# A change to a kernel

A Trainium2 kernel in raw Bass. Each change is traced through the code before it is run; then its result is given, and at the end why.

## The inputs

From the reference program:

~~~python
kernel_name = 'mk_recurrent_d1_jaxref_r4_c70a21'
~~~

The reference program's inputs, by name, type and shape:

~~~text
L0_attn_x: float32 [4, 1024, 256]
L0_attn_W_q: float32 [256, 256]
L0_attn_W_k: float32 [256, 256]
L0_attn_W_v: float32 [256, 256]
L0_attn_W_o: float32 [256, 256]
L0_ffn_wqkv: float32 [2, 256, 1536]
L0_ffn_q_scale: float32 [2, 64]
L0_ffn_k_scale: float32 [2, 64]
L0_ffn_wo: float32 [2, 512, 256]
L0_ffn_ln_g: float32 [2, 256]
L0_ffn_ln_b: float32 [2, 256]
L0_ffn_w1: float32 [2, 256, 1364]
L0_ffn_b1: float32 [2, 1364]
L0_ffn_w2: float32 [2, 682, 256]
L0_ffn_b2: float32 [2, 256]
~~~

## The kernel

This version passes the check below. Parts that the changes do not touch are left out, as marked.

~~~python
import numpy as np
import concourse.bass as bass
from concourse import mybir
from contextlib import ExitStack
F32 = mybir.dt.float32
F32R = mybir.dt.float32r
BF16 = mybir.dt.bfloat16
ALU = mybir.AluOpType
ACT = mybir.ActivationFunctionType
AX = mybir.AxisListType
P = 128
D = 256
KD = D // P
BATCH, SEQ = 4, 1024
TOK = BATCH * SEQ
TILES = TOK // P
TPB = SEQ // P
SUP = 4
SUPERS = TILES // SUP
ST_ROWS = BATCH * (SEQ + 1)
CH, CD = 16, 16
GH = 4
CG = CH // GH
# ... lines 24 to 30 left out
LAYERS = 2
# ... lines 32 to 35 left out
HC = 6
# ... lines 37 to 42 left out
ONE = 1
# ... lines 44 to 51 left out
def stack_transfers(K, QKP, VA, n, u):
    qs, ks, vin, _, _ = K.stacks
    parts = QKP[n].rearrange("(z h d) c s -> z c d h s", z=2, h=GH)
    out = []
    for r, (a, k) in enumerate(PAIRS):
# ... lines 57 to 64 stand in the diff
        mine = []
        def sem(name):
            mine.append(c.enter_context(nc.semaphore(name)))
            return mine[-1]
        wst, whi, wlo = (t[:, :, 0:768] for t in W.weights)
        xin = sb("p1_xin", [P, 2, SUP, D], F32)
        stt = sb("p1_stt", [P, 2, SUP, 6], F32)
        mv = sb("p1_mv", [P, 2, SUP, 2], F32)
        ve = sb("p1_ve", [P, 2, SUP], F32)
        rstd = sb("p1_rstd", [P, 2, SUP], F32)
        xn = sb("p1_xn", [P, 2, SUP, D], F32)
        thi = sb("p1_thi", [P, 2, KD, SUP * P], F32R)
        tlo = sb("p1_tlo", [P, 2, KD, SUP * P], F32R)
        parts = sb("p1_parts", [P, CG, 3, SUP * P], BF16)
        rest = sb("p1_rest", [P, CG, SUP * P], F32)
        vst = sb("p1_vst", [P, 2, CG, SUP, GH * CD], F32)
        pT = ps("p1_pT", [P, KD, 512], F32)
# ... lines 82 to 88 stand in the diff
        xn_stored, part_stored, v_stored = K.stored
        t_ready, t_hi, t_lo = sem("p1_t_ready"), sem("p1_t_hi"), sem("p1_t_lo")
        q_ready, part0, rest_ready, part1, part2 = (
            sem("p1_q_ready"), sem("p1_part0"), sem("p1_rest_ready"), sem("p1_part1"), sem("p1_part2"))
        v_ready, v_copied = sem("p1_v_ready"), sem("p1_v_copied")
        x_t = x.rearrange("(s n p) d -> s p n d", n=SUP, p=P)
        va_t = VA.rearrange("b g p (f n) c -> b f p g n c", f=2)
        block = c.enter_context(nc.Block())
        def steps(e, first, step):
            first()
            for s in range(SUPERS):
                step(s, s % 2, s // 2, s == SUPERS - 1)
        @block.sync
        def _(sp):
# ... lines 103 to 109 stand in the diff
            def store_xn(s, j, it):
                sp.wait_ge(xn_ready, ONE + s + 1)
                row = s * SUP * P + it + 1
                sp.dma_start(X[bass.ds(row, SUP * P), :].rearrange("(n p) d -> p n d", p=P),
                             xn[:, j]).then_inc(xn_stored[j], 16)
            def rest_of(s, j, it):
                for g in range(CG):
                    sp.wait_ge(part2, ONE + CG + s * CG + g + 1)
                    sp.dma_start(QKP[it * CG + g, :, :, j * 512:(j + 1) * 512],
                                 parts[:, g]).then_inc(part_stored[g], 16)
                    if g == 1 and s + 1 < SUPERS:
                        rows_of(s + 1, 1 - j)
                sp.wait_ge(v_copied, ONE + 2 + s * 2 + 2)
                sp.dma_start(va_t[it, j], vst[:, j]).then_inc(v_stored[j], 16)
            def first_group(turn):
                if turn == 0:
                    sp.wait_ge(part_stored[0], ONE + 2 * 16)
                    for i in range(2):
                        sp.wait_ge(v_stored[i], ONE + 16)
                share = -(-LOADS // FIRST_TURNS)
                for transfer in stack_transfers(K, QKP, VA, 0, 0)[turn * share:(turn + 1) * share]:
# ... lines 131 to 138 stand in the diff
                    first_group(s - FIRST_AT)
            steps(sp, lambda: rows_of(0, 0), step)
            for j in range(2):
                sp.wait_ge(xn_stored[j], ONE + 16 * SUPERS // 2)
            sp.wait_ge(K.zeroed, 32)
        @block.gpsimd
        def _(pool):
# ... lines 146 to 153 left out
            pool.sem_inc(part2, CG)
            def rstd_of(s, j):
                pool.wait_ge(mv_ready, ONE + (s + 1) * SUP)
                pool.sem_inc(K.passed, 1)
                pool.tensor_scalar(ve[:, j], mv[:, j, :, 1], 1e-5, None, ALU.add).then_inc(ve_ready, 1)
                pool.wait_ge(ve_ready, ONE + s + 1)
                pool.tensor_tensor(rstd[:, j], ve[:, j], K.mhalf[:, 0:SUP], ALU.pow).then_inc(rstd_ready, 1)
            def step(s, j, it, final):
                for g in range(CG):
                    pool.wait_ge(part1, ONE + s * CG + g + 1)
                    pool.tensor_tensor(parts[:, g, 2], rest[:, g], parts[:, g, 1],
# ... lines 165 to 170 stand in the diff
                pool.wait_ge(masked, ONE + 6)
                pool.affine_select(out=K.later[:, 512 - P:512], in_=K.later[:, 512 - P:512], compare_op=ALU.is_ge,
                                   fill=NEG, base=0, pattern=[[-1, P]], channel_multiplier=1).then_inc(masked, 1)
# ... lines 174 to 183 left out
                                       base=0, pattern=[[1, P]], channel_multiplier=-1).then_inc(masked, 1)
            def first():
                rstd_of(0, 0)
# ... lines 187 to 194 stand in the diff
            act.wait_ge(w_loaded, ONE + 32)
            act.activation(whi[:, :, :], wst[:, :, :], ACT.Copy).then_inc(w_hi, 1)
# ... lines 197 to 212 stand in the diff
            start_at_one(dve, mine + K.stacks[4] + K.stored + K.att_stored)
# ... lines 214 to 222 stand in the diff
                    dve.bn_aggr(mv[:, j, n], stt[:, j, n]).then_inc(mv_ready, 1)
            def normalise(s, j, it):
# ... lines 225 to 231 stand in the diff
                dve.wait_ge(t_hi, ONE + s + 1)
                dve.tensor_tensor(tlo[:, j], pT[:, :, :], thi[:, j].bitcast(F32), ALU.subtract).then_inc(t_lo, 1)
            def first():
                moments(0, 0, 0)
                normalise(0, 0, 0)
                dve.wait_ge(w_hi, ONE + 1)
                dve.tensor_tensor(wlo[:, :, :], wst[:, :, :], whi[:, :, :].bitcast(F32), ALU.subtract).then_inc(w_split, 1)
# ... lines 239 to 247 stand in the diff
                    dve.tensor_tensor(rest[:, g], pQ[:, g], parts[:, g, 0], ALU.subtract).then_inc(rest_ready, 1)
                    if g == CG - 2 and s + 2 < SUPERS:
# ... lines 250 to 261 stand in the diff
            def transposes(s, j):
                if s == 0:
                    pe.wait_ge(K.made, 6)
                pe.wait_ge(xn_ready, ONE + s + 1)
                pe.wait_ge(t_lo, ONE + s)
                for k in range(KD):
                    for n in range(SUP):
                        ins = pe.transpose(pT[:, k, n * P:(n + 1) * P], xn[:, j, n, k * P:(k + 1) * P], K.ident[:, :])
                ins.then_inc(t_ready, 1)
            def first():
                transposes(0, 0)
                pe.wait_ge(w_split, ONE + 1)
            def step(s, j, it, final):
                pe.wait_ge(t_lo, ONE + s + 1)
                for g in range(CG):
                    pe.wait_ge(rest_ready, ONE + s * CG + g + 1)
                    ws = slice(g * P, (g + 1) * P)
                    terms = [(w, t, k) for k in range(KD) for w, t in ((whi, thi), (whi, tlo), (wlo, thi))]
                    for i, (w, t, k) in enumerate(terms):
                        ins = pe.matmul(pQ[:, g], w[:, k, ws], t[:, j, k], start=i == 0, stop=i == len(terms) - 1)
                    ins.then_inc(q_ready, 1)
                    if g == CG - 2 and not final:
                        transposes(s + 1, 1 - j)
                for n in range(SUP):
                    v, o = n // 2, n % 2
                    if o == 0:
                        pe.wait_ge(v_copied, ONE + s * 2 + v + 1)
# ... lines 289 to 292 left out
                    if o == 1:
                        ins.then_inc(v_ready, 1)
            steps(pe, first, step)
def phase_causal(nc, K, W, X, QKP, VA, AO, wqkv):
    ITERS = BATCH * CG
    RING = 3
    MAXJOBS = [(h, i, ch) for i in range(TPB - 1, -1, -1) for h in range(GH) for ch in range(1 + i // 4)]
    NJ = len(MAXJOBS)
    PER = [6, 3, 6, 3, 6, 4, 5, 3, 3, 0, 0, 0]
    EARLY = {9: (0, 4), 10: (4, 6), 11: (6, 9)}
    PLACES = [(2, 3), (2, 6), (2, 3), (0, 1), (2, 4), (0, 3), (2, 3), (1, 7), (3, 8), (3, 3), (5, 5), (2, 6)]
    NEARLY = max(end for _, end in EARLY.values())
# ... lines 305 to 334 left out
        half, j = STEPS[k]
        q0 = max(half * HALF, j * P)
        return q0, (half + 1) * HALF - q0
    with ExitStack() as c:
        sb = lambda n, s, d: c.enter_context(nc.sbuf_tensor(n, s, d))
        ps = lambda n, s, d: c.enter_context(nc.psum_tensor(n, s, d))
        mine = []
        def sem(name):
            mine.append(c.enter_context(nc.semaphore(name)))
            return mine[-1]
# ... lines 345 to 358 left out
        ones = sem("ca_ones")
        shifted = [sem(f"ca_shifted{i}") for i in range(SLOTS)]
        ring_full, ring_free = sem("ca_ring_full"), sem("ca_ring_free")
        min_done, hi_done, split_done = sem("ca_min_done"), sem("ca_hi_done"), sem("ca_split_done")
        s_ready, p_ready, pv_done = sem("ca_s_ready"), sem("ca_p_ready"), sem("ca_pv_done")
# ... lines 364 to 369 stand in the diff
            first()
            for n in range(ITERS):
                step(n, n % SLOTS, n // SLOTS, n > 0, min(ITERS - 1 - n, 2))
        @block.gpsimd
        def _(pool):
# ... lines 375 to 380 left out
            def spread(u, it):
                pool.wait_ge(loaded[u % SLOTS], ONE + (it + 1 + u // SLOTS) * LOADS * 16)
                pool.sem_inc(K.passed, 1)
# ... lines 384 to 386 left out
            def step(n, u, it, started, more):
                for i, k in enumerate(DIAGONAL):
# ... lines 389 to 392 left out
                    for pair in range(2):
                        p = pr[:, k % 2, pair, :, 0:P]
                        pool.wait_ge(p_ready, ONE + 2 + n * 2 * NSTEP + 2 * k + pair + 1)
                        pool.sem_inc(K.passed, 1)
# ... lines 397 to 400 left out
        def _(sp):
            def load(n, u):
                xn_stored, part_stored, v_stored = K.stored
                sp.wait_ge(part_stored[n % CG], ONE + (n // CG + 1) * 2 * 16)
                for i in range(2):
                    sp.wait_ge(v_stored[i], ONE + (n // CG + 1) * 16)
                for transfer in stack_transfers(K, QKP, VA, n, u):
                    sp.dma_start(*transfer).then_inc(loaded[u], 16)
            def place_shift(u, jobs):
                sp.wait_ge(ring_free, ONE + RING + jobs)
                for part in range(2):
                    sp.dma_start(qs[SHIFT_ROW + part:SHIFT_ROW + part + 1, u, :, :],
                                 shift[part * GH:(part + 1) * GH, :]).then_inc(shifted[u], 16)
            def store(n, half, jobs):
                sp.wait_ge(ring_free, ONE + RING + jobs)
                sp.dma_start(ao_t[n // CG, half, n % CG], att[:, half].rearrange("p t h d -> p t (h d)"))\
                  .then_inc(att_stored[half], 16)
            def first():
                for n in range(1, SLOTS):
# ... lines 420 to 426 stand in the diff
                    sp.wait_ge(s_ready, ONE + n * 2 * NSTEP)
                    load(n - 1 + SLOTS, (u - 1) % SLOTS)
                for job, kind, half in sum(at, []):
                    if kind == "out":
                        store(n - half, half, n * RJ + job + 1)
                    elif kind == "shift":
                        place_shift((u + 1) % SLOTS, n * RJ + job + 1)
            run(sp, first, step)
            store(ITERS - 1, 1, (ITERS - 1) * RJ + NJ + 3)
        @block.tensor
        def _(pe):
            def ring(job, n):
                pe.wait_ge(ring_free, ONE + n * RJ + job + 1)
                return pR[job % RING]
            def maxima(idx, n, u, job):
                h, i, ch = MAXJOBS[idx]
                k0 = ch * 512
                w = min((i + 1) * P - k0, 512)
                bank = ring(*job)
                pe.matmul(bank[:, 0:w], qs[0:SHIFT_ROW, u, h, i * P:(i + 1) * P],
                          ks[0:SHIFT_ROW, u, h, k0:k0 + w], start=True, stop=True).then_inc(ring_full, 1)
            def load_wait(u, it):
                pe.wait_ge(loaded[u % SLOTS], ONE + (it + 1 + u // SLOTS) * LOADS * 16)
            def turn_shift(n, job):
                pe.wait_ge(split_done, ONE + n + 1)
                view = ring(*job)[0:2 * GH, :].bitcast(BF16)
                for i in range(TPB):
                    ins = pe.transpose(view[:, i * P:(i + 1) * P], nms[:, i].rearrange("p a h -> p (a h)"),
                                       K.identb[:, :])
                ins.then_inc(ring_full, 1)
# ... lines 457 to 482 left out
            def turn_out(n, half, job):
# ... lines 484 to 487 left out
                ins.then_inc(ring_full, 1)
            def first():
# ... lines 490 to 499 stand in the diff
                    for job, kind, which in jobs:
                        if kind == "max":
                            maxima(which, n + 1, (u + 1) % SLOTS, (job, n))
                        elif kind == "early":
                            if which == 0:
                                load_wait(u + 2, it)
                            maxima(which, n + 2, (u + 2) % SLOTS, (job, n))
                        elif kind == "shift":
                            turn_shift(n + 1, (job, n))
# ... lines 509 to 513 left out
                for k in range(NSTEP):
# ... lines 515 to 521 left out
                    elif started:
# ... lines 523 to 526 left out
            turn_out(ITERS - 1, 1, (NJ + 2, ITERS - 1))
        @block.scalar
        def _(act):
# ... lines 530 to 540 left out
                        copy_out(n, 0)
                        if 0 <= n - SPLIT_AT < 3:
                            qkv_high(act, W, 0, n - SPLIT_AT)
# ... lines 544 to 555 stand in the diff
                jb, n = job
                dve.wait_ge(ring_full, ONE + n * RJ + jb + 1)
                if ch * 512 + w == (i + 1) * P:
                    dve.sem_inc(K.passed, 1)
                    dve.tensor_tensor_reduce(masked[:, jb % RING, 0:w], pR[jb % RING][:, 0:w], later[:, 512 - w:512],
                                             -1.0, BIG, ALU.add, ALU.min, mx[:, i, h, ch:ch + 1])\
                       .then_inc(ring_free, 1)
                else:
                    dve.tensor_reduce(mx[:, i, h, ch:ch + 1], pR[jb % RING][:, 0:w], AX.X, ALU.max,
                                      negate=True).then_inc(ring_free, 1)
            def split(n, jobs_before):
                dve.wait_ge(ring_free, ONE + RING + jobs_before)
                dve.tensor_tensor(nm[:, :, :], mx[:, :, :, 0], mx[:, :, :, 1], ALU.min).then_inc(min_done, 1)
                dve.wait_ge(min_done, ONE + n + 1)
                dve.tensor_copy(nms[:, :, 0], nm[:, :, :]).then_inc(hi_done, 1)
                dve.wait_ge(hi_done, ONE + n + 1)
                dve.tensor_tensor(nms[:, :, 1], nm[:, :, :], nms[:, :, 0], ALU.subtract).then_inc(split_done, 1)
            def take_shift(job):
                jb, m = job
                dve.wait_ge(ring_full, ONE + m * RJ + jb + 1)
                dve.tensor_copy(shift[:, :], pR[jb % RING][0:2 * GH, :].bitcast(BF16)).then_inc(ring_free, 1)
            def take_out(n, half, job):
                jb, m = job
                dve.wait_ge(ring_full, ONE + m * RJ + jb + 1)
                v = pR[jb % RING][:, :].rearrange("p (t h c) -> p t h c", t=SUP, h=GH)
                dve.reciprocal(rec[:, half], v[:, :, :, CD]).then_inc(rec_done, 1)
                dve.wait_ge(rec_done, ONE + n * 2 + half + 1)
                dve.wait_ge(att_stored[half], ONE + n * 16)
                dve.tensor_tensor(att[:, half], v[:, :, :, 0:CD],
                                  rec[:, half, :, :, None].broadcast_to([P, SUP, GH, CD]),
                                  ALU.mult).then_inc(ring_free, 1)
            def first():
# ... lines 588 to 596 stand in the diff
                    if kind == "early":
                        take_max(which, (job, n))
                    elif kind == "max":
                        take_max(which, (job, n))
                        if which == NJ - 1:
                            split(n + 1, n * RJ + job + 1)
                    elif kind == "shift":
                        dve.wait_ge(shifted[u], ONE + (it + 1) * 2 * 16)
                        take_shift((job, n))
                    else:
                        take_out(n - which, which, (job, n))
            dve.sem_inc(ring_free, RING)
            run(dve, first, step)
            take_out(ITERS - 1, 1, (NJ + 2, ITERS - 1))
def load_row(sp, W, layer, X, w, j):
    r0 = stage_row(2 * layer, w)
    sp.dma_start(W.xt[:, j], X[bass.ds(r0, P), :]).then_inc(W.sems["x_loaded"][j], 16)
    sp.dma_start(W.hs[:, j], X[bass.ds(r0 - 1, P), P:D]).then_inc(W.sems["x_loaded"][j], 16)
def load_rows(sp, W, layer, X):
    for w in range(4):
        load_row(sp, W, layer, X, w, w)
# ... lines 618 to 622 left out
def qkv_high(act, W, layer, z):
    st, hi, _ = (t[:, :, z * INNER:(z + 1) * INNER] for t in W.weights)
    act.wait_ge(W.sems["qkv_loaded"][z], ONE + (layer + 1) * 16)
    act.activation(hi, st, ACT.Copy).then_inc(W.sems["w_hi"], 1)
def split_qkv(e, W, layer, z):
    st, hi, lo = (t[:, :, z * INNER:(z + 1) * INNER] for t in W.weights)
    e.wait_ge(W.sems["w_hi"], ONE + 4 * layer + z + 1)
    e.tensor_tensor(lo, st, hi.bitcast(F32), ALU.subtract).then_inc(W.sems["w_split"], 1)
# ... lines 631 to 638 left out
    half = slice(3 * P * part, (3, WHOLE)[part] * P)
# ... lines 640 to 642 left out
def phase_window(nc, K, W, F, layer, X, wqkv, wo, qk_scales, w1, ln_g, ln_b, b1):
# ... lines 644 to 648 left out
    S = W.sems
    g0 = layer * NW
# ... lines 651 to 657 left out
    def blocks(j):
# ... lines 659 to 668 left out
    with nc.Block() as block:
        @block.sync
        def _(sp):
            def load(w, j, it):
                load_row(sp, W, layer, X, w, j % 4)
            if layer:
                for i in range(2):
                    sp.wait_ge(F.sems["x2_stored"][i], ONE + layer * (SUPERS // 2) * 16)
# ... lines 677 to 688 left out
            def start_feed():
                HA = WHOLE * P
                sp.wait_ge(S["w_split"], ONE + 4 * layer + 4)
                sp.sem_inc(K.passed, 1)
                sp.wait_ge(F.sems["cleared"], ONE + 2 * layer + 1)
                sp.sem_inc(K.passed, 1)
# ... lines 695 to 703 left out
                sp.sem_inc(K.passed, 1)
# ... lines 705 to 864 left out
        def _(dve):
            def split(i, lo, st, hi):
                dve.wait_ge(S["w_hi"], ONE + 4 * layer + i + 1)
                dve.tensor_tensor(lo, st, hi.bitcast(F32), ALU.subtract).then_inc(S["w_split"], 1)
            def lo_of(w, j, it):
                dve.wait_ge(S["t_hi"], ONE + g0 + w + 1)
                dve.tensor_tensor(tlo[:, j % 2], pX[:, 3, 0:D].rearrange("p (k t) -> p k t", k=KD),
                                  thi[:, j % 2].bitcast(F32), ALU.subtract).then_inc(S["t_lo"], 1)
# ... lines 873 to 891 left out
            def maxima(w, j, it, hf):
                dve.wait_ge(S["s_ready"], ONE + 2 * (g0 + w) + hf + 1)
                dve.sem_inc(K.passed, 1)
                keys = len(blocks(j)) * P
                for n in range(4 * hf, 4 * hf + 4):
                    ins = dve.tensor_tensor_reduce(sm[:, n, 0:keys], pS[:, n // 2, n % 2, 0:keys], masks[:, j % 2, 0:keys],
                                                   -1.0, BIG, ALU.add, ALU.min, nmax[:, n:n + 1])
                ins.then_inc(S["max_ready"], 1)
            def normalise(w, j, it, hf):
                dve.wait_ge(S["exp_done"], ONE + 2 + 2 * (g0 + w) + hf + 1)
                dve.reciprocal(rsum[:, 4 * hf:4 * hf + 4], sums[:, 4 * hf:4 * hf + 4]).then_inc(S["rsum_ready"], 1)
                dve.wait_ge(S["rsum_ready"], ONE + 2 * (g0 + w) + hf + 1)
                keys = len(blocks(j)) * P
                for h in range(4 * hf, 4 * hf + 4):
                    ins = dve.tensor_scalar(pn[:, h, 0:keys], pe_[:, h, 0:keys], rsum[:, h:h + 1], None, ALU.mult)
                ins.then_inc(S["pn_ready"], 1)
# ... lines 908 to 1130 left out
def phase_feed(nc, K, W, F, layer, X, wqkv, w2, b2, AO, x, woc, out):
# ... lines 1132 to 1135 left out
     ahi, alo, xb, x2, pT, pH, pO) = F.tensors
    w1_st, w1_hi, w1_lo = W.weights
    S = F.sems
    g0 = layer * NS
# ... lines 1140 to 1160 left out
    with nc.Block() as block:
        @block.sync
        def _(sp):
# ... lines 1164 to 1173 left out
            def load_x(s, j):
                sp.dma_start(xr[:, j], X[bass.ds(row(2 * layer + 1, s), N), :].rearrange("(n p) d -> p n d", p=P))\
                  .then_inc(S["x_loaded"][j], 16)
# ... lines 1177 to 1208 left out
            if closing:
                sp.wait_ge(S["w_split"], ONE + 4 * layer + 4)
                sp.dma_start(wo_st, woc.rearrange("(k p) n -> p k n", p=P)).then_inc(O.wo_loaded, 16)
                for i in range(2):
                    sp.wait_ge(K.att_stored[i], ONE + BATCH * CG * 16)
# ... lines 1214 to 1240 left out
        def _(pool):
            pool.memset(w2_st[:, HC - 1], 0.0).then_inc(S["cleared"], 1)
            def rstd_of(s, j):
                pool.wait_ge(S["mv_ready"], ONE + (g0 + s + 1) * SUP)
                pool.sem_inc(K.passed, 1)
                pool.tensor_scalar(ve[:, j], mv[:, j, :, 1], 1e-5, None, ALU.add).then_inc(S["ve_ready"], 1)
                pool.wait_ge(S["ve_ready"], ONE + g0 + s + 1)
                pool.tensor_tensor(rstd[:, j], ve[:, j], K.mhalf[:, 0:SUP], ALU.pow).then_inc(S["rstd_ready"], 1)
            def add_b2(s, j, it):
                pool.wait_ge(S["x_loaded"][j], ONE + (layer * (NS // 2) + it + 1) * 16)
# ... lines 1251 to 1284 left out
        def _(act):
            def turned(s, j):
# ... lines 1287 to 1292 left out
                act.activation(thi[j][:, :, :], hf[:, :, :], ACT.Copy).then_inc(S["t_hi"], 1)
            def gelus(s, j, midway=lambda: None):
                for ch in range(HC):
                    if ch == HC // 2:
                        midway()
                    u = (g0 + s) * HC + ch
                    act.wait_ge(S["g_ready"], ONE + u + 1)
                    act.wait_ge(S["act_ready"], ONE + u + 1)
                    rows = slice(0, P) if ch < WHOLE else slice(GATE_ROW, GATE_ROW + TAIL)
                    act.activation(gl[rows, ch % 2], pH[rows, ch % 2, 1], ACT.Gelu, bias=b1g[rows, ch:ch + 1])\
# ... lines 1303 to 1308 stand in the diff
                act.wait_ge(O.turned, ONE + s + 1)
                for k in range(KD):
                    ins = act.activation(a_hi(s)[k], pT[:, k], ACT.Copy)
                ins.then_inc(O.hi, 1)
            def silus(s):
                act.wait_ge(S["x2_ready"], ONE + 2 + SUP * (g0 + s + 1))
                act.wait_ge(O.prod_ready, ONE + s * 2)
# ... lines 1316 to 1323 stand in the diff
                if within(s, 0) is not None:
                    gelus(s, j)
                if s == 1:
                    turned(s + 1, 1 - j)
                if not closing and s == L:
                    act.wait_ge(S["g_ready"], ONE + (g0 + NS) * HC)
                    for z in range(3):
                        qkv_high(act, W, layer + 1, z)
                if closing and s == 1:
                    act.wait_ge(O.wo_loaded, ONE + 16)
                    act.activation(O.wo_hi[:, :, :], wo_st, ACT.Copy).then_inc(O.wo_split, 1)
# ... lines 1335 to 1343 left out
            if closing:
                for n in range(SUP):
                    act.wait_ge(S["x2_ready"], ONE + 2 + SUP * (g0 + L) + n + 1)
                    act.activation(by_tile(gate[1], n), x2[:, L % 2, n], ACT.Silu).then_inc(O.gate_ready, 1)
        @block.vector
        def _(dve):
            def stats(s, j, it, half):
                dve.wait_ge(S["h_loaded"][j], ONE + (layer * (NS // 2) + it + 1) * 32)
                for n in range(2 * half, 2 * half + 2):
                    dve.bn_stats(stt[:, j, n], hh[:, j, n]).then_inc(S["stats"], 1)
            def means(s, j):
                dve.wait_ge(S["stats"], ONE + (g0 + s) * SUP + SUP)
                dve.sem_inc(K.passed, 1)
                for n in range(SUP):
                    dve.bn_aggr(mv[:, j, n], stt[:, j, n]).then_inc(S["mv_ready"], 1)
            def normalise(s, j, half):
                dve.wait_ge(S["rstd_ready"], ONE + g0 + s + 1)
                for n in range(2 * half, 2 * half + 2):
                    ins = dve.tensor_scalar(hn[j][:, n], hh[:, j, n], mv[:, j, n, 0:1], rstd[:, j, n:n + 1],
                                            ALU.subtract, ALU.mult)
                if half:
                    ins.then_inc(S["hn_ready"], 1)
            def lo_of(s, j):
                dve.wait_ge(S["t_hi"], ONE + g0 + s + 1)
                dve.tensor_tensor(tlo[j][:, :, :], hf[:, :, :], thi[j][:, :, :].bitcast(F32), ALU.subtract).then_inc(S["t_lo"], 1)
# ... lines 1369 to 1381 left out
            def tail_low(s, j):
                u = (g0 + s) * HC + WHOLE
                rows = slice(GATE_ROW, GATE_ROW + TAIL)
                dve.wait_ge(S["a_hi"], ONE + u + 1)
                dve.tensor_tensor(ahi[rows, j, WHOLE], af[rows, WHOLE % 2], ahi[rows, j, WHOLE].bitcast(F32),
                                  ALU.subtract).then_inc(S["tail_lo"], 1)
# ... lines 1388 to 1410 left out
            def residual(s, j, it):
                dve.wait_ge(S["xb_ready"], ONE + g0 + s + 1)
                if closing:
                    dve.wait_ge(O.gate_ready, ONE + max(s - 1, 0))
# ... lines 1415 to 1420 stand in the diff
                        tail_low(s + 1, 1 - j)
                    if not closing and s == L - 1 and n:
                        split_qkv(dve, W, layer + 1, n - 1)
# ... lines 1424 to 1432 left out
                    dve.tensor_tensor(x2[:, j, n], pO[:, n % 2, 0:D], xb[:, j, n], ALU.add).then_inc(S["x2_ready"], 1)
                if closing and s == L:
                    closing_tile(2)
                    closing_tile(3)
            def body(s, j, it):
                for ch in range(HC):
                    gated(s, j, ch)
                    if within(s, 2) is not None:
                        if ch < 2:
# ... lines 1442 to 1451 stand in the diff
                stats(1, 1, 0, half)
            means(1, 1)
            for half in range(2):
# ... lines 1455 to 1476 stand in the diff
                       .then_inc(O.wo_split, 1)
                if closing and s == NS:
# ... lines 1479 to 1482 left out
        def _(pe):
# ... lines 1484 to 1492 left out
            def up(s, j, midway=lambda: None):
                pe.wait_ge(S["t_lo"], ONE + g0 + s + 1)
                for ch in range(HC):
                    if ch == HC // 2:
                        midway()
                    u = (g0 + s) * HC + ch
# ... lines 1499 to 1516 left out
            def attend(s):
                pe.wait_ge(O.lo_ready, ONE + s + 1)
                if s == L - 1:
                    pe.wait_ge(S["act_ready"], ONE + 2 + (g0 + NS) * HC)
# ... lines 1521 to 1529 left out
            def down(s, j):
                for n in range(SUP):
# ... lines 1532 to 1540 left out
                    pe.wait_ge(S["tail_lo"], ONE + g0 + s + 1)
# ... lines 1542 to 1549 left out
            pe.wait_ge(S["w_split"], ONE + 4 * layer + 1)
            def midway():
                pe.wait_ge(S["w_split"], ONE + 4 * layer + 3)
                turn(1, 1)
            up(0, 0, midway)
            def step(s, j, it):
                if s > 1 and within(s, 1) is not None:
                    turn(s + 1, 1 - j)
                if within(s, 0) is not None:
                    up(s, j, lambda: turn_a(s - 2) if closing and s >= 2 else None)
                    if s == 1:
                        turn(s + 1, 1 - j)
                        pe.wait_ge(S["w_split"], ONE + 4 * layer + 4)
# ... lines 1563 to 1570 left out
def start_at_one(e, sems):
    for s in sems:
        for x in (s if isinstance(s, list) else [s]):
            e.sem_inc(x, ONE)
# ... lines 1575 to 1579 left out
    W.tensors = (
        sb("wo_st", [P, KI, D], F32), sb("wo_hi", [P, KI, D], F32R), sb("wo_lo", [P, KI, D], F32R),
        sb("scales", [P, 4, LD], F32), sb("tab", [P, TPB, 4, LD], F32),
        W.xt, W.hs,
        sb("thi", [P, 2, KD, P], F32R), sb("tlo", [P, 2, KD, P], F32R),
        sb("qk", [P, 2, 2 * INNER], F32), sb("sq", [P, 2 * INNER], F32),
# ... lines 1586 to 1596 left out
    F.b1a, F.b1g = sb("b1a", [P, HC], F32), sb("b1g", [P, HC], F32)
    F.lng, F.lnb = sb("lng", [P, KD], F32), sb("lnb", [P, KD], F32)
    F.stt, F.mv = sb("stt", [P, 2, SUP, 6], F32), sb("mv", [P, 2, SUP, 2], F32)
    F.ve, F.rstd = sb("ve", [P, 2, SUP], F32), sb("rstd", [P, 2, SUP], F32)
    F.hn, F.hf = sb("hn0", [P, SUP, D], F32), sb("hf", [P, KD, N], F32)
    F.thi, F.tlo = sb("thi0", [P, KD, N], F32R), sb("tlo0", [P, KD, N], F32R)
# ... lines 1603 to 1606 left out
    F.tensors = (
        sb("w2_st", [P, HC, D], F32), sb("w2_hi", [P, HC, D], F32R), sb("w2_lo", [P, HC, D], F32R),
        F.b1a, F.b1g, F.lng, F.lnb,
        sb("b2t", [P, D], F32), F.hh, sb("xr", [P, 2, SUP, D], F32),
        F.stt, F.mv, F.ve, F.rstd, [F.hn, sb("hn1", [P, SUP, D], F32)], F.hf,
        [F.thi, sb("thi1", [P, KD, N], F32R)], [F.tlo, sb("tlo1", [P, KD, N], F32R)], sb("gl", [P, 2, N], F32),
# ... lines 1613 to 1619 left out
def program(nc, x, wqk, wv, woc, wqkv, wo, qk_scales, ln_g, ln_b, w1, b1, w2, b2, tables, out):
    with ExitStack() as c:
        sb = lambda n, s, d: c.enter_context(nc.sbuf_tensor(n, s, d))
        X = nc.dram_tensor("X", [(2 * LAYERS + 1) * ST_ROWS, D], F32, kind="Internal").ap()
        QKP = nc.dram_tensor("QKP", [BATCH * CG, P, 3, SEQ], BF16, kind="Internal").ap()
        VA = nc.dram_tensor("VA", [BATCH, CG, P, TPB, GH * CD], F32, kind="Internal").ap()
        AO = nc.dram_tensor("AO", [TOK, D], F32, kind="Internal").ap()
        K = Named()
        K.passed = c.enter_context(nc.semaphore("passed"))
        K.ident = sb("ident", [P, P], F32)
        K.identb = sb("identb", [P, P], BF16)
        K.mhalf = sb("mhalf", [P, 2 * LH], F32)
        K.zeros = sb("zeros", [(2 * LAYERS + 1) * BATCH, D], F32)
        K.masks = sb("masks", [P, 2, 2 * P], F32)
        K.base = sb("base", [P, TPB, 4, LD], F32)
# ... lines 1635 to 1651 left out
        K.starts = [(x, ONE) for sems in (WS, FS) for v in sems.values() for x in (v if isinstance(v, list) else [v])]
# ... lines 1653 to 1655 left out
        K.made = c.enter_context(nc.semaphore("made"))
        K.zeroed = c.enter_context(nc.semaphore("zeroed"))
        K.tables = tables
        W, F = Named(), Named()
        W.weights = (sb("big_st", [P, KD, 2 * HC * P], F32), sb("big_hi", [P, KD, 2 * HC * P], F32R),
                     sb("big_lo", [P, KD, 2 * HC * P], F32R))
        W.sems, F.sems, F.closing = WS, FS, OS
        W.xt, W.hs, W.x1 = sb("w_xt", [P, 4, D], F32), sb("w_hs", [P, 4, P], F32), sb("w_x1", [P, 2, D], F32)
        F.hh, F.x2 = sb("f_hh", [P, 2, SUP, D], F32), sb("f_x2", [P, 2, SUP, D], F32)
        K.att = sb("ca_att", [P, 2, SUP, GH, CD], F32)
        K.att_stored = [c.enter_context(nc.semaphore(f"ca_att_stored{i}")) for i in range(2)]
        with ExitStack() as c1:
            K.stacks = (c1.enter_context(nc.sbuf_tensor("ca_qs", [SROWS, SLOTS, GH, SEQ], BF16)),
                        c1.enter_context(nc.sbuf_tensor("ca_ks", [SROWS, SLOTS, GH, SEQ], BF16)),
                        c1.enter_context(nc.sbuf_tensor("ca_vin", [P, SLOTS, TPB, GH * CD], F32)),
                        c1.enter_context(nc.sbuf_tensor("ca_va", [P, SLOTS, TPB, GH * VW], F32)),
                        [c1.enter_context(nc.semaphore(f"ca_loaded{i}")) for i in range(SLOTS)])
            K.later = c1.enter_context(nc.sbuf_tensor("ca_later", [P, 512], F32))
# ... lines 1674 to 1680 stand in the diff
            with ExitStack() as cl:
                shared_tensors(nc, cl, F)
                with ExitStack() as cw:
                    window_tensors(nc, cw, W)
                    phase_window(nc, K, W, F, layer, X, wqkv, wo, qk_scales, w1, ln_g, ln_b, b1)
                with ExitStack() as cf:
                    feed_tensors(nc, cf, F)
                    phase_feed(nc, K, W, F, layer, X, wqkv, w2, b2, AO, x, woc, out)
def rotary_tables():
    f = np.float32
    half = np.arange(0, LD, 2, dtype=f)
# ... lines 1692 to 1724 left out
~~~

## The check

Each version is built for the chip and then run in the instruction-level simulator with its race detector on. The run must end, and the outputs must be finite and agree with the reference within bounds. A version can fail by a data race, a semaphore race, a deadlock, NaN or inf, wrong values, a read of memory that it has not written, or a refusal by the build. The simulator fills memory that was never written with NaN and refuses most reads of bytes that still belong to an earlier tile.

## Change 1, to the kernel above

~~~diff
--- before.py
+++ after.py
@@ -57,8 +57,9 @@
         rows = slice(r * CD, (r + 1) * CD)
         out += [(qs[rows, u], parts[0, a]), (ks[rows, u], parts[1, k])]
     return out + [(vin[:, u], VA[n // CG, n % CG])]
-def phase_project(nc, K, W, x, X, QKP, VA, wqk, wv):
+def phase_project(nc, K, W, F, x, X, QKP, VA, wqk, wv):
     FIRST_AT, FIRST_TURNS = 2, 4
+    AHEAD = 6
     with ExitStack() as c:
         sb = lambda n, s, d: c.enter_context(nc.sbuf_tensor(n, s, d))
         ps = lambda n, s, d: c.enter_context(nc.psum_tensor(n, s, d))
@@ -82,7 +83,8 @@
         pQ = ps("p1_pQ", [P, 4, 512], F32)
         pV = ps("p1_pV", [P, 2, 2, D], F32)
         w_loaded, w_hi, w_split, masked = sem("p1_w_loaded"), sem("p1_w_hi"), sem("p1_w_split"), sem("p1_masked")
-        x_loaded = [sem(f"p1_x_loaded{i}") for i in range(2)]
+        x_loaded = [sem(f"p1_x_loaded{i}") for i in range(AHEAD)]
+        blocks = [xin[:, 0], xin[:, 1], F.hh[:, 0], F.hh[:, 1], F.x2[:, 0], F.x2[:, 1]]
         stats = sem("p1_stats")
         mv_ready, ve_ready, rstd_ready = sem("p1_mv_ready"), sem("p1_ve_ready"), sem("p1_rstd_ready")
         xn_ready = sem("p1_xn_ready")
@@ -103,7 +105,8 @@
             sp.dma_start(xin[:, 0], x_t[0]).then_inc(x_loaded[0], 16)
             sp.dma_start(wst[:, :, 0:512], wqk.rearrange("(k p) n -> p k n", p=P)).then_inc(w_loaded, 16)
             sp.dma_start(wst[:, :, 512:768], wv.rearrange("(k p) n -> p k n", p=P)).then_inc(w_loaded, 16)
-            sp.dma_start(xin[:, 1], x_t[1]).then_inc(x_loaded[1], 16)
+            for i in range(1, AHEAD):
+                sp.dma_start(blocks[i], x_t[i]).then_inc(x_loaded[i], 16)
             sp.dma_start(K.base[:, :, :, :], K.tables).then_inc(K.zeroed, 16)
             sp.wait_ge(K.made, 1)
             sp.dma_start(X.rearrange("(g r) d -> g r d", r=SEQ + 1)[:, 0, :], K.zeros[:, :]).then_inc(K.zeroed, 16)
@@ -131,8 +134,8 @@
                     sp.dma_start(*transfer).then_inc(K.stacks[4][0], 16)
             def rows_of(s, j):
                 store_xn(s, j, s // 2)
-                if s + 2 < SUPERS:
-                    sp.dma_start(xin[:, j], x_t[s + 2]).then_inc(x_loaded[j], 16)
+                if s + AHEAD < SUPERS:
+                    sp.dma_start(blocks[s], x_t[s + AHEAD]).then_inc(x_loaded[s], 16)
             def step(s, j, it, final):
                 rest_of(s, j, it)
                 if FIRST_AT <= s < FIRST_AT + FIRST_TURNS:
@@ -165,6 +168,8 @@
                                        ALU.subtract).then_inc(part2, 1)
                     if g == CG - 2 and s + 2 < SUPERS:
                         rstd_of(s + 2, j)
+                for t, n in K.starts[s::SUPERS]:
+                    pool.sem_inc(t, n)
             def causal_presets():
                 pool.memset(K.mx[:, :, :, :], BIG)
                 pool.memset(K.later[:, :], 0.0).then_inc(masked, 1)
@@ -187,8 +192,6 @@
                 rstd_of(1, 1)
                 window_masks()
                 causal_presets()
-                for t, n in K.starts:
-                    pool.sem_inc(t, n)
             steps(pool, first, step)
         @block.scalar
         def _(act):
@@ -197,16 +200,27 @@
             def hi_of(s, j):
                 act.wait_ge(t_ready, ONE + s + 1)
                 act.activation(thi[:, j], pT[:, :, :], ACT.Copy).then_inc(t_hi, 1)
+            def high(s, g):
+                act.wait_ge(q_ready, ONE + s * CG + g + 1)
+                act.wait_ge(part_stored[g], ONE + s * 16)
+                act.activation(parts[:, g, 0], pQ[:, g], ACT.Copy).then_inc(part0, 1)
+            def middle(s, g):
+                act.wait_ge(rest_ready, ONE + CG + s * CG + g + 1)
+                act.activation(parts[:, g, 1], rest[:, g], ACT.Copy).then_inc(part1, 1)
             def step(s, j, it, final):
                 for g in range(CG):
-                    u = s * CG + g
-                    act.wait_ge(q_ready, ONE + u + 1)
-                    act.wait_ge(part_stored[g], ONE + s * 16)
-                    act.activation(parts[:, g, 0], pQ[:, g], ACT.Copy).then_inc(part0, 1)
-                    act.wait_ge(rest_ready, ONE + CG + u + 1)
-                    act.activation(parts[:, g, 1], rest[:, g], ACT.Copy).then_inc(part1, 1)
+                    high(s, g)
+                    if g:
+                        middle(s, g - 1)
                     if g == CG - 2 and not final:
                         hi_of(s + 1, 1 - j)
+                middle(s, CG - 1)
+                for v in range(2):
+                    act.wait_ge(v_ready, ONE + s * 2 + v + 1)
+                    if v == 0:
+                        act.wait_ge(v_stored[j], ONE + it * 16)
+                    act.activation(vst[:, j, :, 2 * v:2 * v + 2],
+                                   pV[:, v].rearrange("p n (g c) -> p g n c", g=CG), ACT.Copy).then_inc(v_copied, 1)
             steps(act, lambda: hi_of(0, 0), step)
         @block.vector
         def _(dve):
@@ -214,9 +228,9 @@
             dve.sem_inc(rest_ready, CG)
             dve.sem_inc(v_copied, 2)
             def moments(s, j, it):
-                dve.wait_ge(x_loaded[j], ONE + (it + 1) * 16)
+                dve.wait_ge(x_loaded[s % AHEAD], ONE + (s // AHEAD + 1) * 16)
                 for n in range(SUP):
-                    dve.bn_stats(stt[:, j, n], xin[:, j, n]).then_inc(stats, 1)
+                    dve.bn_stats(stt[:, j, n], blocks[s % AHEAD][:, n]).then_inc(stats, 1)
                 dve.wait_ge(stats, ONE + s * SUP + SUP)
                 dve.sem_inc(K.passed, 1)
                 for n in range(SUP):
@@ -225,7 +239,7 @@
                 dve.wait_ge(xn_stored[j], ONE + it * 16)
                 dve.wait_ge(rstd_ready, ONE + s + 1)
                 for n in range(SUP):
-                    ins = dve.tensor_scalar(xn[:, j, n], xin[:, j, n], mv[:, j, n, 0:1], rstd[:, j, n:n + 1],
+                    ins = dve.tensor_scalar(xn[:, j, n], blocks[s % AHEAD][:, n], mv[:, j, n, 0:1], rstd[:, j, n:n + 1],
                                             ALU.subtract, ALU.mult)
                 ins.then_inc(xn_ready, 1)
             def lo_of(s, j):
@@ -239,9 +253,9 @@
                 lo_of(0, 0)
                 moments(1, 1, 0)
             def step(s, j, it, final):
+                if not final:
+                    normalise(s + 1, 1 - j, it + j)
                 for g in range(CG):
-                    if g == 1 and not final:
-                        normalise(s + 1, 1 - j, it + j)
                     u = s * CG + g
                     dve.wait_ge(part0, ONE + u + 1)
                     dve.wait_ge(part2, ONE + u + 1)
@@ -250,12 +264,6 @@
                         moments(s + 2, j, it + 1)
                     if g == CG - 2 and not final:
                         lo_of(s + 1, 1 - j)
-                for v in range(2):
-                    dve.wait_ge(v_ready, ONE + s * 2 + v + 1)
-                    if v == 0:
-                        dve.wait_ge(v_stored[j], ONE + it * 16)
-                    dve.tensor_copy(vst[:, j, :, 2 * v:2 * v + 2],
-                                    pV[:, v].rearrange("p n (g c) -> p g n c", g=CG)).then_inc(v_copied, 1)
             steps(dve, first, step)
         @block.tensor
         def _(pe):
@@ -364,6 +372,7 @@
         cut, va_preset, va_ready = sem("ca_cut"), sem("ca_va_preset"), sem("ca_va_ready")
         ot_copied, rec_done = sem("ca_ot_copied"), sem("ca_rec_done")
         att_stored = K.att_stored
+        by_dve = [ring_full, ring_free, min_done, hi_done, split_done, rec_done]
         ao_t = AO.rearrange("(b f t p) (g c) -> b f g p t c", b=BATCH, f=2, p=P, g=CG)
         block = c.enter_context(nc.Block())
         def run(e, first, step):
@@ -420,7 +429,7 @@
                     load(n, n)
                 load_rows(sp, W, 0, X)
                 load_qkv(sp, W, 0, wqkv)
-                place_shift(0, NJ + NEARLY + 1)
+                place_shift(0, NJ + 1)
             def step(n, u, it, started, more):
                 at, _ = plan(started, more)
                 if n and n - 1 + SLOTS < ITERS:
@@ -490,10 +499,10 @@
                 pe.wait_ge(loaded[0], ONE + LOADS * 16)
                 for idx in range(NJ):
                     maxima(idx, 0, 0, (idx, 0))
+                turn_shift(0, (NJ, 0))
                 load_wait(1, 0)
                 for idx in range(NEARLY):
-                    maxima(idx, 1, 1, (NJ + idx, 0))
-                turn_shift(0, (NJ + NEARLY, 0))
+                    maxima(idx, 1, 1, (NJ + 1 + idx, 0))
             def step(n, u, it, started, more):
                 at, _ = plan(started, more)
                 def do(jobs):
@@ -544,12 +553,13 @@
             def copy_out(n, half):
                 act.wait_ge(pv_done, ONE + n * NSTEP + (TPB // 2, NSTEP)[half])
                 act.activation(ot[:, half], pO[:, :], ACT.Copy).then_inc(ot_copied, 1)
+            start_at_one(act, [t for t in mine if t not in by_dve])
             act.sem_inc(p_ready, 2)
             run(act, lambda: None, step)
             copy_out(ITERS - 1, 1)
         @block.vector
         def _(dve):
-            start_at_one(dve, mine)
+            start_at_one(dve, by_dve)
             def take_max(idx, job):
                 h, i, ch = MAXJOBS[idx]
                 w = min((i + 1) * P - ch * 512, 512)
@@ -588,9 +598,9 @@
                 for idx in range(NJ):
                     take_max(idx, (idx, 0))
                 split(0, NJ)
+                take_shift((NJ, 0))
                 for idx in range(NEARLY):
-                    take_max(idx, (NJ + idx, 0))
-                take_shift((NJ + NEARLY, 0))
+                    take_max(idx, (NJ + 1 + idx, 0))
             def step(n, u, it, started, more):
                 at, _ = plan(started, more)
                 for job, kind, which in sum(at, []):
@@ -1303,6 +1313,9 @@
                        .then_inc(S["gelu_done"], 1)
                     act.wait_ge(S["act_ready"], ONE + 2 + u + 1)
                     act.activation(ahi[:, j, ch], af[:, ch % 2], ACT.Copy).then_inc(S["a_hi"], 1)
+                    if s == 0 and ch == 0:
+                        act.wait_ge(S["w_loaded"], ONE + (layer + 1) * 4 * 16)
+                        act.activation(w2_hi[:, :, :], w2_st[:, :, :], ACT.Copy).then_inc(S["w_hi"], 1)
                     if closing and ch == HC // 2 and s >= 2:
                         attended(s - 2)
             def attended(s):
@@ -1316,8 +1329,6 @@
                 act.activation(gate[0], x2[:, s % 2].rearrange("p (k n) d -> p k (n d)", k=KD), ACT.Silu)\
                    .then_inc(O.gate_ready, 1)
             gelus(0, 0, lambda: turned(1, 1))
-            act.wait_ge(S["w_loaded"], ONE + (layer + 1) * 4 * 16)
-            act.activation(w2_hi[:, :, :], w2_st[:, :, :], ACT.Copy).then_inc(S["w_hi"], 1)
             def step(s, j, it):
                 if s > 1 and within(s, 1) is not None:
                     turned(s + 1, 1 - j)
@@ -1415,6 +1426,8 @@
                 else:
                     dve.wait_ge(S["x2_stored"][j], ONE + (layer * (NS // 2) + it) * 16)
                 for n in range(SUP):
+                    if s == 0 and n == 2:
+                        lo_of(2, 0)
                     if n >= 2 and within(s, 3) is not None:
                         normalise(s + 3, 1 - j, n - 2)
                     if n == SUP - 1 and within(s, 1) is not None:
@@ -1442,10 +1455,11 @@
                             stats(s + 2, j, it + 1, ch)
                         elif ch == 2:
                             means(s + 2, j)
-                    if s == 1 and ch == 2:
-                        dve.wait_ge(S["w_hi"], ONE + 4 * layer + 4)
-                        dve.tensor_tensor(w2_lo[:, :, :], w2_st[:, :, :], w2_hi[:, :, :].bitcast(F32), ALU.subtract)\
-                           .then_inc(S["w_split"], 1)
+                    if s == 1 and ch == 0:
+                        tail_low(0, 0)
+                    elif s == 1 and ch == 1:
+                        for half in range(2):
+                            normalise(2, 0, half)
                     if closing and ch == WHOLE - 1 and s >= 2:
                         attended_lo(s - 2)
             for half in range(2):
@@ -1455,22 +1469,21 @@
                 normalise(1, 1, half)
             for ch in range(HC):
                 gated(0, 0, ch)
-                if ch == HC // 2:
+                if ch == 2:
+                    dve.wait_ge(S["w_hi"], ONE + 4 * layer + 4)
+                    dve.tensor_tensor(w2_lo[:, :, :], w2_st[:, :, :], w2_hi[:, :, :].bitcast(F32), ALU.subtract)\
+                       .then_inc(S["w_split"], 1)
+                elif ch == HC // 2:
                     lo_of(1, 1)
                 elif ch == WHOLE - 1:
                     for half in range(2):
                         stats(2, 0, 1, half)
                     means(2, 0)
-            tail_low(0, 0)
-            for half in range(2):
-                normalise(2, 0, half)
             def step(s, j, it):
                 if s > 1 and within(s, 1) is not None:
                     lo_of(s + 1, 1 - j)
                 if within(s, 0) is not None:
                     body(s, j, it)
-                if s == 1:
-                    lo_of(s + 1, 1 - j)
                 if closing and s == 1:
                     dve.wait_ge(O.wo_split, ONE + 1)
                     dve.tensor_tensor(O.wo_lo[:, :, :], wo_st, O.wo_hi[:, :, :].bitcast(F32), ALU.subtract)\
@@ -1674,7 +1687,7 @@
             K.mx = c1.enter_context(nc.sbuf_tensor("ca_mx", [P, TPB, GH, 2], F32))
             K.stored = [[c1.enter_context(nc.semaphore(f"p1_{n}{i}")) for i in range(k)]
                         for n, k in (("xn_stored", 2), ("part_stored", CG), ("v_stored", 2))]
-            phase_project(nc, K, W, x, X, QKP, VA, wqk, wv)
+            phase_project(nc, K, W, F, x, X, QKP, VA, wqk, wv)
             phase_causal(nc, K, W, X, QKP, VA, AO, wqkv)
         for layer in range(LAYERS):
             W.name, F.name = ("w_", "wb_")[layer], ("f_", "fb_")[layer]
~~~

### Trace

1. Hunks in order.
- Project: F parameter, AHEAD=6, six `x_loaded`, six `blocks` (xin, F.hh, F.x2 halves); `rows_of` refills `blocks[s]`; `K.starts` spread over pool steps.
- ACT: `high`/`middle` skewed by one group, and the V copy moves from DVE to ACT.
- DVE: `normalise` moves before g=0.
- Causal: shift job moves from NJ+NEARLY to NJ; semaphore starts divide between ACT and DVE.
- Feed: w2_hi at s=0, ch=0; w2_lo at s=0, ch=2; `tail_low(0,0)` and `normalise(2,0)` enter body(1); `lo_of(2,0)` enters residual(0), n=2.

2. Names and shapes. `F.hh` and `F.x2` are [P,2,SUP,D] F32, set in `program` before `phase_project`. Each half matches xin's [P,SUP,D] and `x_t[i]`. Neither is touched by other printed project lines, and DMA may write SBUF.

3. Refills. s=0 puts x_t[6] in blocks[0], s=1 puts x_t[7] in blocks[1]; s=2 gives 8<8, false. Could a refill overtake a reader? `rows_of` first calls `store_xn`, which waits `xn_ready, ONE + s + 1`, raised by the last normalise of block s. bn_stats of that block precede it through `stats`. Moments(6) waits `x_loaded[0]` ≥ ONE+32 and moments(5) `x_loaded[5]` ≥ ONE+16. Each semaphore has at most one DMA in flight. Closed.

4. `normalise(s+1)` before g=0. At s=0 it needs rstd of 1: moments(1) is in DVE `first`, rstd_of(1,1) in pool `first`. At s=3 it needs rstd of 4, from pool step 2 at g=2, which needs part1 of (2,2). ACT gives that in middle(2,2), after high(2,3). That needs q_ready of (2,3), for which PE waits rest_ready from step 1 and transposes(3), whose xn came at DVE step 2's start. No return to DVE step 3. At s=6 the chain is the same; s=7 is final.
xn slot at s=2: normalise(3,1,1) waits xn_stored[1] ≥ 17, issued by rows_of(1) within SP step 0. PE's read of xn for block 1 finished before lo_of(1), in DVE step 0. Slot free.

5. ACT skew. Step order is high0, high1, middle0, high2, middle1, hi_of, high3, middle2, middle3, V. Does DVE need a middle too early? rest(s,g) waits part2 ≥ ONE+u+1 with CG preset, so part2 of the previous step. rest(s,g) waits part0, which high gives first. lo_of after g=2 waits hi_of; hi_of needs PE transposes after q(s,2), which need t_lo of s. `middle` writes parts[...,1] after high(s,g) has waited part_stored[g]. rest[g] is rewritten only after part2, after both readers. The loop is acyclic.

6. V copy. Presets leave v_copied at 3. PE at s=0 waits 2 and 3; at s=1, v=0 it waits 4, one ACT copy. PE's first wait of 2 cannot be met without DVE's start and preset, and ACT's first increment follows PE's v_ready. So the increments stay ordered. pV[:,v] is 2*256*4 = 2048 bytes, one bank, read by ACT only between v_ready and v_copied. pT has 2 banks and pQ 4, separate. `vst` is guarded by `v_stored[j] ≥ ONE + it*16`; v=1 follows v=0 on ACT. SP waits v_copied ≥ ONE+2+2s+2, both copies. An ACT Copy from PSUM to fp32 SBUF is legal.

7. `K.starts[s::SUPERS]` over s=0..7 covers each entry once. The W and F semaphores are first incremented in causal's `load_rows` or after it, in a later Block. No printed project line uses one. Lines 1653-1655 are hidden.

8. Causal jobs. PE: NJ maxima, shift as job NJ, then NJ+1+idx. DVE has the same order, SP waits ring_free ≥ ONE+RING+NJ+1. Total stays NJ+NEARLY+1, so step 0's job numbers hold. PE's shift waits split_done ONE+1, which DVE reaches after NJ maxima with no need of a later job. Could maxima of slot 1 overwrite `mx` before split(0) reads it? min_done is waited inside split. `shift` is next written after `shifted[u]` is waited. SP writes qs SHIFT_ROW rows of slot 0 while PE reads rows 0:SHIFT_ROW of slot 1: disjoint.

9. Split starts. ring_full, ring_free, min_done, hi_done, split_done, rec_done remain with DVE, all in `mine`. The others start at ACT. Can producers run past a missing start? `shifted` waits need 33, both DMAs plus the start. s_ready could only run on through p_ready, which ACT starts and presets by 2. Pool's and PE's waits on cut, ones, va_preset are in omitted lines; the printed ones show no early satisfaction.

10. w2_hi at ch=0. ACT has done gelu(0) and a_hi(0), so DVE's gated(0) is complete. w_loaded needs 64 per layer; its issuing SP lines are left out. The write signals w_hi 4*layer+4. DVE waits on that after gated(2), needing only ACT's ch 0..2. Then gated(3), lo_of(1,1) needs turned(1,1), at ACT's midway before gelu(3); PE's midway wants w_split 3, already below this one. No cycle. Any earlier w_split counts are produced in omitted lines and cannot be judged.

11. `tail_low(0,0)` after gated(1,0). It reads af[:, WHOLE%2]. With `ch < WHOLE` and HC=6 the tail chunk is 5, parity 1. gated(1,0) uses parity 0; parity 1 is next written in gated(1,1), after the read. a_hi ≥ 6 is given before gelu(1,0), so no block. Is the adjacent read-then-write on DVE a hazard? It is write-after-read on one engine: the Trainium skill says ScalarE/VectorE queues are strict FIFO and that a VectorE op normally starts once the pipe empties; its stale case is a read after a write. gated's own waits are hidden. PE down(0) waits tail_lo before using ahi.

12. `normalise(2,0)` at ch=1. It waits rstd_ready g0+3 from means(2,0) at s=0, ch=4. stats(3,1) uses slot 1 of stt and hh, while this uses slot 0. hn[0] was last read by PE's transposes for s=0, in an earlier Block. PE turn(2) follows up(1), which needs only gated progress, so hn_ready arrives in time.

13. `lo_of(2,0)` at residual(0), n=2. It waits t_hi from turned(2), ACT after gelus(1), itself after PE turn(2), before down(0). PE down(0) n=2 wants an x2_ready that n=0 gave. up(2) waits t_lo afterwards. hf is rewritten by turned(3), needing hn_ready(3) from normalise(3, half 1) at n=3, after this lo_of. The tlo[0] reader up(0) is done. Once per layer, as before; t_lo order 0,1,2 holds.

14. Weighing. No printed line gives a cycle, an unguarded slot or a miscount. The riskiest new access is the V copy on ACT together with the af read beside gated(1,1); `pe.wait_ge(v_copied, ...)` closes the first and the parity placement after gated(1,0) the second. The remaining doubt lies in omitted waits (w_loaded issue, causal starts). The forecast is a pass.

Verdict before the run: it passes the check (chance of passing: 80 in 100).

### Result

The version failed with a data race.

~~~text
RaceCondition: Single-core race (core 0)
WRITE(f_af) without proper synchronization with prior op READ(f_af) which is DVE instruction #2654, but this WRITE is only synchronized with DVE instructions through #2651.
Prior Instruction I-17906 : DVE TensorTensor wait:S[f_a_hi]>=7 out=[dt.float32r@f_ahi_set+395776:[[6144, 42], [1, 512]]] in=[dt.float32@f_af_set+66048:[[1024, 42], [1, 512]], dt.float32@f_ahi_set+395776:[[6144, 42], [1, 512]]] op=AluOpType.subtract  update:S[f_tail_lo]++1
Current Instruction I-17909 : DVE TensorScalarPtr wait:S[f_a_lo]>=6 out=[dt.float32@f_af_set+512:[[1024, 128], [1, 512]]] in=[dt.float32@f_pH_set+1024:[[2048, 128], [1, 512]], dt.float32@f_b1a_set+1:[[6, 128], [1, 1]], dt.float32@f_gl_set+512:[[1024, 128], [1, 512]]] op0=AluOpType.add reverse0=False op1=AluOpType.mult reverse1=False apply_transpose=False is_tensor_scalar_addr=False is_scalar_tensor_tensor=True is_tensor_tensor_scan=False negate_second_output=False  update:S[f_act_ready]++1
~~~

## Trying a fix

The message pairs two DVE accesses to odd slot `af[:, 1]`. The prior READ, #2654, is `tail_low(0, 0)`: its wait `a_hi` >= 7 is ONE + 5 + 1 for chunk 5. The current WRITE, waiting `a_lo` >= 6, is `gated(1, 1)`. The change put `tail_low(0, 0)` after `gated(1, 0)`, directly before that write. The chain through ACT's `gelu_done` likely confirms DVE only through the `af` write of `gated(1, 0)`, matching #2651; before the change the read preceded it. Step 11 took queue order as enough.

A repair must show the read complete before the write. `tail_low` already raises `tail_lo`, so a DVE wait for ONE + g0 + 1 does so and keeps the new position. The other printed call, `tail_low(s + 1, 1 - j)`, likely precedes a whole even-chunk `gated`.

~~~diff
--- before.py
+++ after.py
@@ -1458,4 +1458,5 @@
                     if s == 1 and ch == 0:
                         tail_low(0, 0)
+                        dve.wait_ge(S["tail_lo"], ONE + g0 + 1)
                     elif s == 1 and ch == 1:
                         for half in range(2):
~~~

The new wait is met only when `tail_low(0, 0)` completes, so the write of `gated(1, 1)` is ordered after its read. PE's wait ONE + g0 + s + 1 gives the same count for s = 0 in both layers. The awaited increment is already issued, so no cycle arises, and the next one comes later on DVE. The message lies in the feed phase, so a second fault in the moved `normalise(2, 0)` or `lo_of(2, 0)` is the main risk. Chance of passing: 83 in 100.

The patched version passed the check.

The run confirms that the added wait cures the fault for the check, and that no second fault was hidden; the patched version was not run on a chip. DVE gives up only issuing `gated(1, 1)` before `tail_low(0, 0)` completes; the moved call stays. The path through `gelu_done` and the safety of `tail_low(s + 1, 1 - j)` rest on left-out lines of `gated` and `residual`, so those remain guesses. No printed line shows another place to mend.

## Why change 1 failed

The rule that the race detector applies, by the message, is that DVE queue order alone does not order a write after a read. Before the change all of `gated(1, 0)` stood between the two, and a wait on its work likely covered the read.

A chip is likely unharmed: the read's instruction outputs from partition 64 and the write's from partition 0, so under the Trainium skill's VectorE model of held instructions, earlier Vector work finishes first.

On a chip. Only the checker objects to this; by the code and the pages no harm to the result on a chip follows (not run).

The trace in hindsight. Step 11 went wrong. It found the exact pair, "parity 1 is next written in gated(1,1), after the read", then closed it with strict FIFO and a pipe that normally empties. That assumed the race detector accepts queue order on DVE for a write after a read.

The printed code argued against this. `min_done`, `hi_done`, `ve_ready` and `rsum_ready` are waits by an engine on its own increments. They guard reads after writes, but they show that same-engine order is not taken for granted. `tail_low` raises `tail_lo`, and before the patched version no printed DVE line waited on it.

Step 14 then cited the "parity placement after gated(1,0)" as the closing fact, although that placement created the fault.

To carry over. When a read is moved next to the same engine's overwrite of its buffer, look for a wait that proves the read complete before the write. This race detector does not take DVE queue order as that proof, even where the chip's hold rule would order the pair.
